# Tail of the expert phase: per-slot variance moved to the Vector engine, final normalisation order and output scatter waits reworked

A Trainium2 kernel in raw Bass, reviewed for correctness before it was run.

## The reference

~~~python
import numpy as np
import jax
import jax.numpy as jnp
def _softmax(x, axis=-1):
    return jax.nn.softmax(x, axis=axis)
def _gelu(x):
    return jax.nn.gelu(x, approximate=True)
def _silu(x):
    return jax.nn.silu(x)
def _sigmoid(x):
    return jax.nn.sigmoid(x)
def _layernorm(x, axis=-1, eps=1e-05):
    m = jnp.mean(x, axis=axis, keepdims=True)
    v = jnp.var(x, axis=axis, keepdims=True)
    return (x - m) / jnp.sqrt(v + eps)
def _scatter_add(tgt, idx, src, axis=0):
    return tgt.at[idx].add(src)
def _segment_sum(src, seg, n):
    return jax.ops.segment_sum(src, seg, n)
kernel_name = 'mk_seq_postln_d1_jaxref_r4_1a34f2'
def setup_inputs(seed: int=0):
    np.random.seed(seed)
    _w = jnp.asarray
    def _L0_attn_setup():
        import jax, jax.numpy as jnp
        import numpy as np
        B, S, D, H = (2, 512, 256, 16)
        DK = D // H
        THETA = 10000.0
        def _rope_tables(seq_len, d_k, theta):
            pos = jnp.arange(seq_len, dtype=jnp.float32)
            dim = jnp.arange(0, d_k, 2, dtype=jnp.float32)
            inv_freq = 1.0 / theta ** (dim / d_k)
            angle = pos[:, None] * inv_freq[None, :]
            angle = jnp.repeat(angle, 2, axis=-1)
            return (jnp.cos(angle), jnp.sin(angle))
        def _apply_rope(x, cos, sin):
            x1 = x[..., ::2]
            x2 = x[..., 1::2]
            x_perm = jnp.stack([-x2, x1], axis=-1).reshape(x.shape)
            return x * cos + x_perm * sin
        key = jax.random.key(seed)
        ks = jax.random.split(key, 5)
        std = np.sqrt(2.0 / (D + D)).astype(np.float32)
        return {'x': jax.random.normal(ks[0], (B, S, D), dtype=jnp.float32), 'Wq': jax.random.normal(ks[1], (D, D), dtype=jnp.float32) * std, 'Wk': jax.random.normal(ks[2], (D, D), dtype=jnp.float32) * std, 'Wv': jax.random.normal(ks[3], (D, D), dtype=jnp.float32) * std, 'Wo': jax.random.normal(ks[4], (D, D), dtype=jnp.float32) * std}
    _L0_attn_in = _L0_attn_setup()
    def _L0_ffn_setup():
        import jax, jax.numpy as jnp
        import numpy as np
        H = 256
        I = 512
        E = 8
        B, S = (2, 1024)
        EPS = 1e-05
        INIT = 0.02
        def _layernorm(x, w, b):
            mu = jnp.mean(x, axis=-1, keepdims=True)
            var = jnp.mean(jnp.square(x - mu), axis=-1, keepdims=True)
            return (x - mu) * jax.lax.rsqrt(var + EPS) * w + b
        key = jax.random.key(seed)
        ks = jax.random.split(key, 9)
        return {'hidden_states': jax.random.normal(ks[0], (B, S, H), jnp.float32), 'ln_w': jnp.ones((H,), jnp.float32), 'ln_b': jnp.zeros((H,), jnp.float32), 'router_w': jax.random.normal(ks[1], (H, E), jnp.float32) * INIT, 'gate_w': jax.random.normal(ks[2], (E, H, I), jnp.float32) * INIT, 'up_w': jax.random.normal(ks[3], (E, H, I), jnp.float32) * INIT, 'down_w': jax.random.normal(ks[4], (E, I, H), jnp.float32) * INIT, 'sh_gate': jax.random.normal(ks[5], (H, I), jnp.float32) * INIT, 'sh_up': jax.random.normal(ks[6], (H, I), jnp.float32) * INIT, 'sh_down': jax.random.normal(ks[7], (I, H), jnp.float32) * INIT}
    _L0_ffn_in = _L0_ffn_setup()
    _d = {'L0_attn_x': _L0_attn_in['x'], 'L0_attn_Wq': _L0_attn_in['Wq'], 'L0_attn_Wk': _L0_attn_in['Wk'], 'L0_attn_Wv': _L0_attn_in['Wv'], 'L0_attn_Wo': _L0_attn_in['Wo'], 'L0_ffn_ln_w': _L0_ffn_in['ln_w'], 'L0_ffn_ln_b': _L0_ffn_in['ln_b'], 'L0_ffn_router_w': _L0_ffn_in['router_w'], 'L0_ffn_gate_w': _L0_ffn_in['gate_w'], 'L0_ffn_up_w': _L0_ffn_in['up_w'], 'L0_ffn_down_w': _L0_ffn_in['down_w'], 'L0_ffn_sh_gate': _L0_ffn_in['sh_gate'], 'L0_ffn_sh_up': _L0_ffn_in['sh_up'], 'L0_ffn_sh_down': _L0_ffn_in['sh_down']}
    _x0 = _d['L0_attn_x']
    _d['L0_attn_x'] = jax.random.normal(jax.random.fold_in(jax.random.key(seed), 1), (4, 1024, 256), dtype=_x0.dtype)
    del _x0
    return _d
def reference(L0_attn_x, L0_attn_Wq, L0_attn_Wk, L0_attn_Wv, L0_attn_Wo, L0_ffn_ln_w, L0_ffn_ln_b, L0_ffn_router_w, L0_ffn_gate_w, L0_ffn_up_w, L0_ffn_down_w, L0_ffn_sh_gate, L0_ffn_sh_up, L0_ffn_sh_down):
    def _L0_attn_ref(x, Wq, Wk, Wv, Wo):
        import jax, jax.numpy as jnp
        import numpy as np
        B, S, D, H = (2, 512, 256, 16)
        DK = D // H
        THETA = 10000.0
        def _rope_tables(seq_len, d_k, theta):
            pos = jnp.arange(seq_len, dtype=jnp.float32)
            dim = jnp.arange(0, d_k, 2, dtype=jnp.float32)
            inv_freq = 1.0 / theta ** (dim / d_k)
            angle = pos[:, None] * inv_freq[None, :]
            angle = jnp.repeat(angle, 2, axis=-1)
            return (jnp.cos(angle), jnp.sin(angle))
        def _apply_rope(x, cos, sin):
            x1 = x[..., ::2]
            x2 = x[..., 1::2]
            x_perm = jnp.stack([-x2, x1], axis=-1).reshape(x.shape)
            return x * cos + x_perm * sin
        seq_len = x.shape[-2]
        def split_heads(t):
            return t.reshape(*t.shape[:-1], H, DK).swapaxes(-3, -2)
        Q = split_heads(jnp.einsum('bsd,od->bso', x, Wq))
        K = split_heads(jnp.einsum('bsd,od->bso', x, Wk))
        V = split_heads(jnp.einsum('bsd,od->bso', x, Wv))
        cos, sin = _rope_tables(seq_len, DK, THETA)
        Q = _apply_rope(Q, cos, sin)
        K = _apply_rope(K, cos, sin)
        scale = 1.0 / np.sqrt(DK).astype(np.float32)
        logits = jnp.einsum('bhnd,bhmd->bhnm', Q, K) * scale
        causal = jnp.tril(jnp.ones((seq_len, seq_len), dtype=bool))
        logits = jnp.where(causal, logits, -jnp.inf)
        probs = jax.nn.softmax(logits, axis=-1)
        attn = jnp.einsum('bhnm,bhmd->bhnd', probs, V)
        attn = attn.swapaxes(-3, -2).reshape(*x.shape[:-1], D)
        return jnp.einsum('bsd,od->bso', attn, Wo)
    def _L0_ffn_ref(hidden_states, ln_w, ln_b, router_w, gate_w, up_w, down_w, sh_gate, sh_up, sh_down):
        import jax, jax.numpy as jnp
        import numpy as np
        H = 256
        I = 512
        E = 8
        B, S = (2, 1024)
        EPS = 1e-05
        INIT = 0.02
        def _layernorm(x, w, b):
            mu = jnp.mean(x, axis=-1, keepdims=True)
            var = jnp.mean(jnp.square(x - mu), axis=-1, keepdims=True)
            return (x - mu) * jax.lax.rsqrt(var + EPS) * w + b
        b, s, h = hidden_states.shape
        normed = _layernorm(hidden_states, ln_w, ln_b)
        xf = normed.reshape(-1, h)
        logits = xf @ router_w
        top_idx = jnp.argmax(logits, axis=-1)
        top_score = jax.nn.sigmoid(jnp.max(logits, axis=-1))
        def body(acc, ew):
            g, u, d, e = ew
            w = jnp.where(top_idx == e, top_score, 0.0)[:, None]
            xe = xf * w
            hmid = jax.nn.silu(xe @ g) * (xe @ u)
            return (acc + hmid @ d, None)
        routed, _ = jax.lax.scan(body, jnp.zeros_like(xf), (gate_w, up_w, down_w, jnp.arange(E)))
        shared = jax.nn.silu(xf @ sh_gate) * (xf @ sh_up) @ sh_down
        moe_out = (routed + shared).reshape(b, s, h)
        return hidden_states + moe_out
    x = L0_attn_x
    x = _layernorm(x + _L0_attn_ref(x, L0_attn_Wq, L0_attn_Wk, L0_attn_Wv, L0_attn_Wo), axis=-1)
    x = _layernorm(x + _L0_ffn_ref(x, L0_ffn_ln_w, L0_ffn_ln_b, L0_ffn_router_w, L0_ffn_gate_w, L0_ffn_up_w, L0_ffn_down_w, L0_ffn_sh_gate, L0_ffn_sh_up, L0_ffn_sh_down), axis=-1)
    return x
_drawn_inputs = setup_inputs
def setup_inputs(seed=0):
    import zlib
    import numpy as np
    out = dict(_drawn_inputs(seed))
    spreads = {'L0_ffn_ln_w': (1.0, 0.6), 'L0_ffn_ln_b': (0.0, 0.8)}
    factors = {'L0_ffn_router_w': 8.0,
     'L0_ffn_gate_w': 8.0,
     'L0_ffn_up_w': 8.0,
     'L0_ffn_down_w': 8.0,
     'L0_ffn_sh_gate': 4.632,
     'L0_ffn_sh_up': 4.541,
     'L0_ffn_sh_down': 4.569}
    for name, (base, spread) in spreads.items():
        noise = np.random.default_rng([zlib.crc32(name.encode()), seed]).standard_normal(out[name].shape)
        drawn = base * np.exp(spread * noise) if base else spread * noise
        out[name] = jnp.asarray(drawn.astype(out[name].dtype))
    for name, factor in factors.items():
        out[name] = (out[name] * factor).astype(out[name].dtype)
    return out
~~~

## The kernel before

This version passed the check below.

Parts that the change does not touch are left out, as marked.

~~~python
from contextlib import ExitStack
import itertools
import concourse.bass as bass
from concourse import mybir
import numpy as np
F32 = mybir.dt.float32
BF16 = mybir.dt.bfloat16
I32 = mybir.dt.int32
ALU = mybir.AluOpType
ACT = mybir.ActivationFunctionType
X = mybir.AxisListType.X
P = 128
BATCH, SEQ, D = 4, 1024, 256
HEADS = 16
DK = D // HEADS
TOKENS = BATCH * SEQ
DC = D // P
BLOCK = 512
BT = BLOCK // P
BLOCKS = TOKENS // BLOCK
TILES = TOKENS // P
SEQ_TILES = SEQ // P
GROUP = 4
GROUPS = HEADS // GROUP
UNITS = BATCH * GROUPS
GD = GROUP * DK
THETA = 10000.0
EPS = 1e-5
NEG = -3.0e38
PARTS = 3
K_PART = [0, 0, 1, 1, 0, 2]
Q_PART = [0, 1, 0, 1, 2, 0]
ROWS = DK * len(K_PART)
ROWS_MAX = ROWS + PARTS
EXPERTS = 8
INNER = 512
IC = INNER // P
REGION = TOKENS + P
HALF = P // 2
SPLITS = 5
FULLS = 31
LISTED = FULLS + SPLITS - 1
SLOTS = FULLS + SPLITS
SPLIT_FROM = 16
RECORD = D + 16
SQUARE = 32
def wait(eng, semaphore, value):
    if not isinstance(value, int) or value > 0:
        eng.wait_ge(semaphore, value)
def stand(eng, marker):
    eng.sem_inc(marker, 1)
class Bufs:
    def __init__(self, nc, ctx):
        self.nc, self.ctx = nc, ctx
    def sb(self, name, shape, dtype=F32):
        return self.ctx.enter_context(self.nc.sbuf_tensor(name, shape, dtype))
    def ps(self, name, shape, dtype=F32):
        return self.ctx.enter_context(self.nc.psum_tensor(name, shape, dtype))
    def sem(self, name):
        return self.ctx.enter_context(self.nc.semaphore(name))
class Unit:
    RING = 3
# ... lines 63 to 74 left out
OWN_STEPS = 8
# ... lines 76 to 111 left out
class Maxima:
    BANKS = 3
    def __init__(self, nc, early, b, scratch, ident):
# ... lines 115 to 137 left out
        self.normed = b.sem("normed")
        self.pool_stood, self.dve_stood = b.sem("pool_stood_a"), b.sem("dve_stood_a")
        self.max_ps = None
    def bank(self, kind, u, n):
# ... lines 142 to 202 left out
    def reduce(self, dve, u, which):
# ... lines 204 to 206 left out
        for n in which:
# ... lines 208 to 211 left out
            if chunk == t // BT and heads == 1:
                wait(dve, self.piece_reduced, self.PIECES * u.i + n - 3)
                stand(dve, self.dve_stood)
                nc.vector.tensor_tensor_reduce(
                    self.masked_out[:, n % 6, :keys], self.bank("piece", u.i, n)[:, :keys],
# ... lines 217 to 228 left out
    def split_neg(self, pool, u):
# ... lines 230 to 234 left out
        wait(pool, self.neg_loaded, 16 * PARTS * u.i)
        stand(pool, self.pool_stood)
        nc.gpsimd.tensor_copy(neg_parts[:, 0], neg_max[:]).then_inc(self.neg_split, 1)
        pool.wait_ge(self.neg_split, n + 1)
        nc.gpsimd.tensor_tensor(neg_rest[:], neg_max[:], neg_parts[:, 0], ALU.subtract).then_inc(self.neg_split, 1)
        pool.wait_ge(self.neg_split, n + 2)
        stand(pool, self.pool_stood)
        nc.gpsimd.tensor_copy(neg_parts[:, 1], neg_rest[:]).then_inc(self.neg_split, 1)
        pool.wait_ge(self.neg_split, n + 3)
# ... lines 244 to 258 left out
def project(nc, io, keep, scratch):
    v_all, m, qk_ps = keep["v_all"], keep["maxima"], keep["qk_ps"]
    first, second = Unit.number(0), Unit.number(1)
    PAIRS = 2 * BLOCKS
    RING = 4
    LATE = 8
# ... lines 265 to 268 left out
    with ExitStack() as ctx:
# ... lines 270 to 294 left out
        stored = [b.sem(f"stored{r}") for r in range(RING)]
        dve_stood, pool_stood = b.sem("dve_stood"), b.sem("pool_stood")
        x_cols = io["x_cols"].rearrange("(c p) t -> p c t", p=P)
        block = ctx.enter_context(nc.Block(no_gpsimd_drain=True))
# ... lines 299 to 493 left out
class Front:
    RANKS = P
    QUAD = 32
    VEC_STEPS = 17
    CONSTS = 15
    def __init__(self, nc, io, keep, scratch, b):
# ... lines 500 to 525 left out
        self.rstd = b.sb("rstd", [P, BT])
        self.minus_half = b.sb("minus_half", [P, BT])
        self.top = b.sb("top", [P, BT])
        self.score = b.sb("score", [P, 2, BT])
# ... lines 530 to 566 left out
        self.row_tails_set, self.sum_tails_set = b.sem("row_tails_set"), b.sem("sum_tails_set")
        self.dve_stood, self.pool_stood = b.sem("dve_stood"), b.sem("pool_stood")
        self.front_ps = self.route_ps = None
    def turn_out(self, dve, u, c):
# ... lines 571 to 575 left out
        self.nc.vector.transpose(self.out_t[:], self.out_sb[:]).then_inc(self.out_turned, 1)
    def normalise(self, dve, u, c):
        if u.i < 0:
            return
# ... lines 580 to 671 left out
    def take_moments(self, dve, i, source):
# ... lines 673 to 675 left out
        self.link(dve, i, last)
        stand(dve, self.dve_stood)
        for t in range(BT):
            last = nc.vector.bn_aggr(self.moments[:, t], self.stats[:, t])
# ... lines 680 to 755 left out
    def make_rstd(self, pool, i, which):
        nc = self.nc
        k = 2 * i + which
        pool.wait_ge(self.moments_made, k + 1)
        stand(pool, self.pool_stood)
        nc.gpsimd.tensor_scalar(self.var_eps[:], self.moments[:, :, 1], EPS, None, ALU.add).then_inc(self.pool_step, 1)
        pool.wait_ge(self.pool_step, k + 1)
        nc.gpsimd.tensor_tensor(self.rstd[:], self.var_eps[:], self.minus_half[:], ALU.pow).then_inc(self.rstd_made, 1)
    def make_consts(self, pool):
        nc = self.nc
        nc.gpsimd.memset(self.minus_half[:], -0.5).then_inc(self.const_step, 1)
        nc.gpsimd.memset(self.ones[:], 1.0).then_inc(self.const_step, 1)
        nc.gpsimd.memset(self.before[:], 1.0).then_inc(self.const_step, 1)
# ... lines 769 to 784 left out
    def fill_tails(self, sp):
        sp.wait_ge(self.const_step, self.CONSTS)
        for e in range(EXPERTS):
            first = slice(e * REGION, e * REGION + P)
            sp.dma_start(self.scratch["rows"][first], self.tail_row[:, :D]).then_inc(self.row_tails_set, 16)
            sp.dma_start(self.scratch["sums"][first], self.tail_row[:]).then_inc(self.sum_tails_set, 16)
    def start_vector(self, dve):
        nc = self.nc
# ... lines 793 to 809 left out
def attend(nc, io, keep, scratch):
    ident, v_all, m, f = keep["ident"], keep["v_all"], keep["maxima"], keep["front"]
    heads_stored, out_copied, out_turned = f.heads_stored, f.out_copied, f.out_turned
    OPEN = {"turn_heads": (UNITS - 2, 8), "times_wo": (UNITS - 2, 9), "norm": (UNITS - 1, 0), "scale": (UNITS - 1, 3),
            "turn_xf": (UNITS - 1, 7), "route": (UNITS - 1, 9)}
    RING = Unit.RING
    steps, places = m.steps, m.places
    STEPS = len(steps)
    DIAGONAL = [s for s, (c, mt, _) in enumerate(steps) if mt >= BT * c]
    k_stack, q_stack, normed = m.k_stack, m.q_stack, m.normed
    with ExitStack() as ctx:
# ... lines 821 to 827 left out
        pv_done = b.sem("pv_done")
        pool_stood = m.pool_stood
        f.front_ps, f.route_ps = m.max_ps[:, :DC], m.max_ps[:, 0]
        block = ctx.enter_context(nc.Block(no_gpsimd_drain=True))
# ... lines 832 to 941 left out
        def _(dve):
            def step(u):
                for s in range(STEPS):
                    if s == 2:
                        f.turn_out(dve, u.ahead(-1), 1)
                    if s == 4:
                        f.normalise(dve, u.ahead(-1), 1)
                    if s == 6:
                        f.turn_out(dve, u, 0)
                    if s == 7:
                        f.normalise(dve, u, 0)
                    if s == OWN_STEPS:
                        m.combine(dve, u.ahead(1))
# ... lines 955 to 974 left out
        def _(pool):
            for r in range(RING):
                nc.gpsimd.memset(v_ones[:, r], 1.0).then_inc(v_filled, 1)
            def group_v(u):
# ... lines 979 to 981 left out
                pool.wait_ge(v_filled, min(u.i + 1, RING))
                stand(pool, pool_stood)
                nc.gpsimd.tensor_copy(v_ones[:, u.slot, :, :, :DK],
                                      v_all[:, u.i].rearrange("p t (h d) -> p t h d", h=GROUP)).then_inc(v_grouped, 1)
            def drop_later_keys(u, s):
                c, mt, n0 = steps[s]
                pool.wait_ge(exp_done, 2 * (STEPS * u.i + s) + 2)
                stand(pool, pool_stood)
                tile = probs[:, s % RING, :, n0:n0 + P]
                nc.gpsimd.affine_select(out=tile, in_=tile, compare_op=ALU.is_ge, fill=0.0, base=0,
# ... lines 992 to 994 left out
                    if s in DIAGONAL:
                        drop_later_keys(u, s)
                    if s == 8:
                        group_v(u.ahead(1))
                    if s == 9:
                        m.split_neg(pool, u.ahead(1))
                        if u.i == 0:
                            pool.wait_ge(m.neg_split, 4 * 2)
                            f.make_consts(pool)
                    if (u.i, s) == OPEN["norm"]:
                        f.make_rstd(pool, 0, 0)
                    if (u.i, s) == OPEN["scale"]:
                        f.make_rstd(pool, 0, 1)
            group_v(Unit.number(0))
            each_unit(step)
def by_batch(eng, step):
    step(0)
    with eng.Fori(1, BATCH - 1) as batch:
        step(batch)
    step(BATCH - 1)
def feed(nc, io, keep, scratch, out):
    ident, wo_t, gate_w, up_w, down_w = keep["ident"], keep["wo_t"], keep["gate"], keep["up"], keep["down"]
    f = keep["front"]
    ROW_RING, SUM_RING = 4, 3
    sh_gate, sh_up, x1, xf_t, place_i = f.sh_gate, f.sh_up, f.x1, f.xf_t, f.place_i
    token, rstd, minus_half, counts = f.token, f.rstd, f.minus_half, f.counts
    region_i, slot_i, ones_e = f.region_i, f.slot_i, f.ones_e
    row_tails_set, sum_tails_set = f.row_tails_set, f.sum_tails_set
    ffn_in, up_done, added = f.ffn_in, f.up_done, f.added
    dve_stood, pool_stood = f.dve_stood, f.pool_stood
    xf_made, xf_t_kept, placed = f.xf_made, f.xf_t_kept, f.placed
    row_made, token_used = f.row_made, f.token_used
    rows_scattered, sums_scattered, row = f.rows_scattered, f.sums_scattered, f.row
    with ExitStack() as ctx:
        b = Bufs(nc, ctx)
        sh_down = b.sb("sh_down_sb", [P, IC, D])
        total = b.sb("total", [P, 2, BT, RECORD])
        silu = b.sb("silu", [P, 2, INNER])
        hidden_t = b.sb("hidden_t", [P, 2, INNER])
        shared_t = b.sb("shared_t", [P, IC, BLOCK])
        region = b.sb("region", [P, EXPERTS])
        last_base = b.sb("last_base", [P, EXPERTS])
        from_start = b.sb("from_start", [P, EXPERTS])
        ceil_i = b.sb("ceil_i", [P, EXPERTS], I32)
        tiles = b.sb("tiles", [P, EXPERTS])
        ends = b.sb("ends", [P, EXPERTS])
        starts = b.sb("starts", [P, EXPERTS])
        slot = b.sb("slot", [P, LISTED])
        begun = b.sb("begun", [P, LISTED, EXPERTS])
        owner = b.sb("owner", [P, LISTED])
        base = b.sb("base", [P, LISTED])
        bases = b.sb("bases", [P, LISTED, EXPERTS])
        owner_i = b.sb("owner_i", [P, LISTED], I32)
        source_i = b.sb("source_i", [P, LISTED], I32)
        odd_ends = b.sb("odd_ends", [P, EXPERTS])
        extra = b.sb("extra", [P, 1])
        half = b.sb("half", [P, 2 * SPLITS])
        half_base = b.sb("half_base", [P, 2 * SPLITS])
        half_owner = b.sb("half_owner", [P, 2 * SPLITS])
        is_extra = b.sb("is_extra", [P, 2 * SPLITS])
        of_extra = b.sb("of_extra", [P, SPLITS - 1, 2])
        half_source_i = b.sb("half_source_i", [P, 2 * SPLITS], I32)
        half_owner_i = b.sb("half_owner_i", [P, 2 * SPLITS], I32)
        rows = b.sb("rows_in", [P, ROW_RING, D])
        sums = b.sb("sums_in", [P, SUM_RING, RECORD])
        rows_t = f.out_sb[:].rearrange("p (o d) -> p o d", o=2)
        target_i = b.sb("target_i", [P, 2], I32)
        final = f.out_t[:].rearrange("p (o d) -> p o d", o=2)
        slot_stats = b.sb("slot_stats", [P, 6])
        slot_moments = b.sb("slot_moments", [P, 2, 2])
        slot_var = b.sb("slot_var", [P, 1])
        slot_rstd = b.sb("slot_rstd", [P, 2])
        front_ps = b.ps("front_ps", [P, DC, BLOCK])
        gate_ps = b.ps("gate_ps", [P, 2, INNER])
        up_ps = b.ps("up_ps", [P, 2, INNER])
        hidden_ps = b.ps("hidden_ps", [P, INNER])
        down_ps = b.ps("down_ps", [P, D])
        table_step, tables_made, sources_made = b.sem("table_step"), b.sem("tables_made"), b.sem("sources_made")
        halves_made = b.sem("halves_made")
        split_turned, split_kept = b.sem("split_turned"), b.sem("split_kept")
        down_copied = [b.sem("down_copied0"), b.sem("down_copied1")]
        down_now = f.x1
        rows_in = [b.sem(f"rows_in{r}") for r in range(ROW_RING)]
        sums_in = [b.sem(f"sums_in{r}") for r in range(SUM_RING)]
        rows_turned, total_zeroed = b.sem("rows_turned"), b.sem("total_zeroed")
        targets_made, slot_stats_made, slot_moments_made = (
            b.sem("targets_made"), b.sem("slot_stats_made"), b.sem("slot_moments_made"))
        slot_var_made, slot_rstd_made, final_made = (
            b.sem("slot_var_made"), b.sem("slot_rstd_made"), b.sem("final_made"))
        out_stored = [b.sem("out_stored0"), b.sem("out_stored1")]
        gate_done, silu_made, hidden_made = b.sem("gate_done"), b.sem("silu_made"), b.sem("hidden_made")
        down_done = b.sem("down_done")
        down_in = b.sem("sh_down_in")
        f.front_ps, f.route_ps = front_ps, hidden_ps
        block = ctx.enter_context(nc.Block(no_gpsimd_drain=True))
        gate_copied, up_copied, act_stood = b.sem("gate_copied"), b.sem("up_copied"), b.sem("act_stood")
        gate_now = f.heads
        up_now = f.res[:].rearrange("p o t d -> p o (t d)").rearrange("p o (c n) -> p o c n", c=DC)
        def block_down(i, t):
            second = t == 1 or (t == BT - 1 and isinstance(i, int) and i == BLOCKS - 1)
            return hidden_ps[:, D:] if second else down_ps[:]
        def is_split(j):
            return SPLIT_FROM <= j < SPLIT_FROM + SPLITS
        def full_of(j):
            return j if j < SPLIT_FROM else j - SPLITS
        def slot_of(w):
            return w if w < SPLIT_FROM else w + SPLITS
        def copies(j):
            return sum(2 if is_split(k) else 1 for k in range(j + 1))
        def weights_free(eng, done, j):
            if is_split(j) or is_split(j - 1) or is_split(j - 2):
                eng.wait_ge(done, TILES + j)
            elif j >= 2:
                eng.wait_ge(done, TILES + j - 1)
        def rows_loads(j):
            return sum(P // SQUARE * (2 if is_split(k) else 1) for k in range(j % ROW_RING, j + 1, ROW_RING))
        def sums_loads(j):
            return sum(2 if is_split(k) else 1 for k in range(j % SUM_RING, j + 1, SUM_RING))
        def slot_down(j):
            return front_ps[:, 1, :D] if j % 2 else down_ps[:]
        @block.sync
        def _(sp):
            sp.dma_start(sh_down[:], io["sh_down"].rearrange("(c p) n -> p c n", p=P)).then_inc(down_in, 16)
            sp.wait_ge(f.heads_stored[0], 16 * GROUP * (UNITS - 1))
            sp.wait_ge(f.heads_stored[1], 16 * GROUP * (UNITS - 1))
            def step(batch):
                if not (isinstance(batch, int) and batch == 0):
                    f.load(sp, 2 * batch + 1, batch, 1)
                if not (isinstance(batch, int) and batch == BATCH - 1):
                    f.load(sp, 2 * batch + 2, batch + 1, 0)
                if isinstance(batch, int) and batch == 0:
                    f.store_heads(sp, Unit.number(UNITS - 1), 1)
                    sp.wait_ge(f.heads_stored[0], 16 * GROUP * UNITS)
                    sp.wait_ge(f.heads_stored[1], 16 * GROUP * UNITS)
            by_batch(sp, step)
            def load_rows(j):
                if j >= SLOTS:
                    return
                if j >= ROW_RING:
                    sp.wait_ge(rows_turned, j - ROW_RING + 1)
                if is_split(j):
# ... lines 1136 to 1151 left out
            def load_sums(j):
                if j >= SLOTS:
                    return
                if j >= SUM_RING:
                    sp.wait_ge(added, TILES + j - SUM_RING + 1)
                    sp.wait_ge(targets_made, j - SUM_RING + 1)
                if is_split(j):
                    for h in range(2):
                        k = 2 * (j - SPLIT_FROM) + h
                        start = sp.value_load(half_source_i[0:1, k:k + 1], min_val=0, max_val=EXPERTS * REGION - P)
                        sp.dma_start(sums[h * HALF:(h + 1) * HALF, j % SUM_RING],
                                     scratch["sums"][bass.ds(start, HALF)]).then_inc(sums_in[j % SUM_RING], 16)
                    return
                w = full_of(j)
                start = sp.value_load(source_i[0:1, w:w + 1], min_val=0, max_val=EXPERTS * REGION - P)
                sp.dma_start(sums[:, j % SUM_RING], scratch["sums"][bass.ds(start, P)]).then_inc(
                    sums_in[j % SUM_RING], 16)
            sp.wait_ge(sources_made, 1)
            for odd in range(2):
# ... lines 1171 to 1175 left out
            for j in range(2):
                load_sums(j)
            for j in range(SLOTS):
                if j + ROW_RING == SPLIT_FROM:
                    sp.wait_ge(halves_made, 1)
# ... lines 1181 to 1183 left out
        def _(pe):
# ... lines 1185 to 1229 left out
            def expert_gate(j):
                if j >= SLOTS:
                    return
                pe.wait_ge(rows_turned, j + 1)
# ... lines 1234 to 1246 left out
            def expert_up(j):
                if j >= SLOTS:
                    return
                pe.wait_ge(hidden_made, TILES + j - 1)
# ... lines 1251 to 1321 left out
            by_batch(pe, step)
            for j in range(SLOTS):
                expert_gate(j + 1)
                turn_split(j)
# ... lines 1326 to 1328 left out
        def _(act):
# ... lines 1330 to 1333 left out
            def copy_gate(j):
                if j >= SLOTS:
                    return
                weights_free(act, gate_done, j)
                if is_split(j):
                    act.wait_ge(halves_made, 1)
                    for h in range(2):
                        k = 2 * (j - SPLIT_FROM) + h
                        e = act.value_load(half_owner_i[0:1, k:k + 1], min_val=0, max_val=EXPERTS - 1)
                        stand(act, act_stood)
                        nc.scalar.copy(gate_now[:, h], gate_w[:, e]).then_inc(gate_copied, 1)
                    return
                w = full_of(j)
                e = act.value_load(owner_i[0:1, w:w + 1], min_val=0, max_val=EXPERTS - 1)
                stand(act, act_stood)
                nc.scalar.copy(gate_now[:, w % 2], gate_w[:, e]).then_inc(gate_copied, 1)
            def keep_split(j):
# ... lines 1351 to 1354 left out
            def copy_down(j):
# ... lines 1356 to 1360 left out
                if j > SPLIT_FROM:
                    act.wait_ge(down_done, TILES + j)
                stand(act, act_stood)
                nc.scalar.copy(down_now[:, 0], down_w[:, e]).then_inc(down_copied[0], 1)
            def load_weights(e):
# ... lines 1366 to 1398 left out
            by_batch(act, step)
            for j in range(SLOTS):
                if j + 1 < SLOTS:
                    copy_down(j)
                    make_silu(BLOCKS, j + 1)
# ... lines 1404 to 1406 left out
        def _(dve):
# ... lines 1408 to 1425 left out
            def turn_rows(j):
                if j >= SLOTS:
                    return
                dve.wait_ge(rows_in[j % ROW_RING], 16 * rows_loads(j))
# ... lines 1430 to 1432 left out
            def copy_up(j):
                if j >= SLOTS:
                    return
                weights_free(dve, up_done, j)
                if is_split(j):
                    for h in range(2):
                        k = 2 * (j - SPLIT_FROM) + h
                        e = dve.value_load(half_owner_i[0:1, k:k + 1], min_val=0, max_val=EXPERTS - 1)
                        stand(dve, dve_stood)
                        nc.vector.tensor_copy(up_now[:, h], up_w[:, e]).then_inc(up_copied, 1)
                    return
                w = full_of(j)
                e = dve.value_load(owner_i[0:1, w:w + 1], min_val=0, max_val=EXPERTS - 1)
                stand(dve, dve_stood)
                nc.vector.tensor_copy(up_now[:, w % 2], up_w[:, e]).then_inc(up_copied, 1)
            count = [0]
# ... lines 1449 to 1482 left out
            def copy_down(j):
# ... lines 1484 to 1487 left out
                if j > SPLIT_FROM:
                    dve.wait_ge(down_done, TILES + j)
                stand(dve, dve_stood)
                nc.vector.tensor_copy(down_now[:, 1], down_w[:, e]).then_inc(down_copied[1], 1)
            def make_halves(part):
# ... lines 1493 to 1513 left out
                    chain(nc.vector.tensor_scalar(half[:], half[:], extra[:], None, ALU.min))
                if part == 4:
                    chain(nc.vector.tensor_tensor(begun[:, :2 * SPLITS], odd_starts[:].unsqueeze(1).to_broadcast(wide),
                                                  half[:].unsqueeze(2).to_broadcast(wide), ALU.is_le))
                    chain(nc.vector.tensor_tensor(bases[:, :2 * SPLITS], begun[:, :2 * SPLITS],
                                                  half_last[:].unsqueeze(1).to_broadcast(wide), ALU.mult))
                    chain(nc.vector.tensor_reduce(half_base[:], bases[:, :2 * SPLITS], X, ALU.max))
                    chain(nc.vector.tensor_reduce(half_owner[:], begun[:, :2 * SPLITS], X, ALU.add))
                if part == 5:
                    chain(nc.vector.tensor_scalar(half_owner[:], half_owner[:], -1.0, 0.0, ALU.add, ALU.max))
                    chain(nc.vector.tensor_copy(of_extra[:, :, 0], base[:, FULLS:]))
                    chain(nc.vector.tensor_scalar(of_extra[:, :, 1], base[:, FULLS:], float(HALF), None, ALU.add))
                    marked = is_extra[:, :2 * SPLITS - 2].rearrange("p (s h) -> p s h", h=2)
                    chain(nc.vector.tensor_tensor(of_extra[:], of_extra[:], marked, ALU.mult))
                if part == 6:
                    pairs = of_extra[:].rearrange("p s h -> p (s h)")
                    chain(nc.vector.tensor_tensor(half_base[:, :2 * SPLITS - 2], half_base[:, :2 * SPLITS - 2], pairs, ALU.add))
                    marked = is_extra[:, :2 * SPLITS - 2].rearrange("p (s h) -> p s h", h=2)
                    chain(nc.vector.tensor_tensor(of_extra[:], marked, owner[:, FULLS:].unsqueeze(2).to_broadcast(
                        [P, SPLITS - 1, 2]), ALU.mult))
                    chain(nc.vector.tensor_tensor(half_owner[:, :2 * SPLITS - 2], half_owner[:, :2 * SPLITS - 2], pairs, ALU.add))
                if part == 7:
                    chain(nc.vector.tensor_copy(half_source_i[:], half_base[:]))
                    nc.vector.tensor_copy(half_owner_i[:], half_owner[:]).then_inc(halves_made, 1)
                    dve.wait_ge(halves_made, 1)
            def block_step(i, odd, batch, nxt, after):
                def front(part):
                    if nxt is not None:
                        part(dve, i + 1, nxt, 1 - odd)
                front(f.add_heads)
                if nxt is not None:
                    times_up(i, 0)
                front(f.norm_first)
                if nxt is not None:
                    times_up(i, 1)
                front(f.scale_second)
                times_up(i, 2)
                times_up(i, 3)
                front(f.shift_second)
                add_shared(i, 0, odd, batch)
                if nxt is None:
                    turn_rows(0)
                add_shared(i, 1, odd, batch)
                if after is not None:
                    f.turn_heads(dve, i + 2, after, odd)
                add_shared(i, 2, odd, batch)
                front(f.choose)
                front(f.make_score)
                add_shared(i, 3, odd, batch)
                if nxt is None:
                    turn_rows(1)
                    times_up(BLOCKS, 0)
                    copy_up(1)
                front(f.find_place)
            def step(batch):
                last = isinstance(batch, int) and batch == BATCH - 1
                block_step(2 * batch, 0, batch, batch, None if last else batch + 1)
                if last:
                    make_tables()
                    dve.wait_ge(tables_made, 1)
                    dve.wait_ge(keep["weights_in"], 16 * 2 * EXPERTS)
                    copy_up(0)
                block_step(2 * batch + 1, 1, batch, *[None if last else batch + 1] * 2)
            def add_sum(j):
                dve.wait_ge(down_done, TILES + j + 1)
                dve.wait_ge(sums_in[j % SUM_RING], 16 * sums_loads(j))
                if j >= 2:
                    dve.wait_ge(out_stored[j % 2], 16 * (j // 2))
                nc.vector.tensor_tensor(final[:, j % 2], slot_down(j), sums[:, j % SUM_RING, :D],
                                        ALU.add).then_inc(added, 1)
                nc.vector.tensor_copy(target_i[:, j % 2:j % 2 + 1],
                                      sums[:, j % SUM_RING, D:D + 1]).then_inc(targets_made, 1)
                dve.wait_ge(added, TILES + j + 1)
                if j >= 1:
                    dve.wait_ge(slot_moments_made, j)
                nc.vector.bn_stats(slot_stats[:], final[:, j % 2]).then_inc(slot_stats_made, 1)
                dve.wait_ge(slot_stats_made, j + 1)
                stand(dve, dve_stood)
                nc.vector.bn_aggr(slot_moments[:, j % 2], slot_stats[:]).then_inc(slot_moments_made, 1)
            def normalise(j):
                dve.wait_ge(slot_rstd_made, j + 1)
                dve.wait_ge(slot_moments_made, j + 1)
                nc.vector.tensor_scalar(final[:, j % 2], final[:, j % 2], slot_moments[:, j % 2, 0:1],
                                        slot_rstd[:, j % 2:j % 2 + 1], ALU.subtract, ALU.mult).then_inc(final_made, 1)
            dve.wait_ge(total_zeroed, 1)
            f.make_score(dve, 0, 0, 0)
            f.turn_heads(dve, 1, 0, 1)
            f.turn_out(dve, Unit.number(UNITS - 1), 1)
            f.normalise(dve, Unit.number(UNITS - 1), 1)
            by_batch(dve, step)
            for j in range(SLOTS):
                turn_rows(j + 2)
                if j + 1 < SLOTS:
                    times_up(BLOCKS, j + 1)
                if j >= 1:
                    normalise(j - 1)
                copy_up(j + 2)
                copy_down(j + 1)
                add_sum(j)
                make_halves(j - 2)
            normalise(SLOTS - 1)
        @block.gpsimd
        def _(pool):
            def scatter_rows(i, odd):
                pool.wait_ge(placed, i + 1)
                pool.wait_ge(row_made, i + 1)
                stand(pool, pool_stood)
                for t in range(BT):
                    nc.gpsimd.indirect_dma_start(
                        scratch["rows"], bass.IndirectOffsetOnAxis(place_i[:, odd, t:t + 1], 0),
                        row[:, odd, t], None).then_inc(rows_scattered[odd], 16)
            def scatter_sums(i, odd, tiles=range(BT)):
                pool.wait_ge(token_used, i + 1)
                for t in tiles:
                    pool.wait_ge(added, BT * i + t + 1)
                    stand(pool, pool_stood)
                    nc.gpsimd.indirect_dma_start(
                        scratch["sums"], bass.IndirectOffsetOnAxis(place_i[:, odd, t:t + 1], 0),
                        total[:, odd, t], None).then_inc(sums_scattered[odd], 16)
            def front(i, odd):
                f.make_rstd(pool, i, 0)
                f.make_rstd(pool, i, 1)
                if not isinstance(i, int) or i >= 2:
                    scatter_sums(i - 2, odd)
                if isinstance(i, int) and i == BLOCKS - 1:
                    scatter_sums(i - 1, 1 - odd, range(BT - 1))
                scatter_rows(i, odd)
            def step(batch):
                front(2 * batch + 1, 1)
                if not (isinstance(batch, int) and batch == BATCH - 1):
                    front(2 * batch + 2, 0)
            def make_slot_rstd(j):
                pool.wait_ge(slot_moments_made, j + 1)
                nc.gpsimd.tensor_scalar(slot_var[:], slot_moments[:, j % 2, 1:2], EPS, None,
                                        ALU.add).then_inc(slot_var_made, 1)
                if j >= 2:
                    pool.wait_ge(final_made, j - 1)
                pool.wait_ge(slot_var_made, j + 1)
                nc.gpsimd.tensor_tensor(slot_rstd[:, j % 2:j % 2 + 1], slot_var[:], minus_half[:, 0:1],
                                        ALU.pow).then_inc(slot_rstd_made, 1)
            def scatter_out(j):
                pool.wait_ge(final_made, j + 1)
                pool.wait_ge(targets_made, j + 1)
                if j >= 1:
                    pool.wait_ge(out_stored[(j - 1) % 2], 16 * ((j - 1) // 2 + 1))
                nc.gpsimd.indirect_dma_start(
                    out, bass.IndirectOffsetOnAxis(target_i[:, j % 2:j % 2 + 1], 0),
                    final[:, j % 2], None).then_inc(out_stored[j % 2], 16)
            nc.gpsimd.memset(total[:, :, :, D:], 0.0).then_inc(total_zeroed, 1)
            pool.wait_ge(row_tails_set, 16 * EXPERTS)
            pool.wait_ge(sum_tails_set, 16 * EXPERTS)
            scatter_rows(0, 0)
            by_batch(pool, step)
            scatter_sums(BLOCKS - 2, 0, range(BT - 1, BT))
            scatter_sums(BLOCKS - 1, 1)
            for j in range(SLOTS):
                if j >= 1:
                    scatter_out(j - 1)
                make_slot_rstd(j)
            scatter_out(SLOTS - 1)
            pool.wait_ge(out_stored[0], 16 * ((SLOTS + 1) // 2))
            pool.wait_ge(out_stored[1], 16 * (SLOTS // 2))
def layer(nc, io, out):
    scratch = {
        "qk": [nc.dram_tensor(f"{n}_parts", [UNITS, PARTS, GD, SEQ], BF16).ap() for n in "qk"],
        "heads": nc.dram_tensor("heads_rows", [UNITS, 2, BLOCK, GD], F32).ap(),
        "rows": nc.dram_tensor("expert_rows", [EXPERTS * REGION, D], F32).ap(),
        "sums": nc.dram_tensor("expert_sums", [EXPERTS * REGION, RECORD], F32).ap(),
    }
    with ExitStack() as ctx:
        b = Bufs(nc, ctx)
        keep = {
            "ident": b.sb("ident", [P, P]),
            "wo_t": b.sb("wo_t", [P, DC, D]),
            "weights_in": b.sem("weights_in"),
            "down_in": b.sem("down_in"),
        }
        with ExitStack() as early_ctx:
            early = Bufs(nc, early_ctx)
            keep["maxima"] = Maxima(nc, early, b, scratch, keep["ident"])
            keep["qk_ps"] = early.ps("qk_ps", [P, 2, 2, BLOCK])
        keep["gate"] = b.sb("gate_sb", [P, EXPERTS, DC, INNER])
        keep["up"] = b.sb("up_sb", [P, EXPERTS, DC, INNER])
        shared = b.sb("v_then_down", [P, TOKENS * D // P])
        keep["v_all"] = shared[:].rearrange("p (u t e) -> p u t e", u=UNITS, t=SEQ_TILES)
        keep["down"] = shared[:].rearrange("p (e c d) -> p e c d", e=EXPERTS, c=IC)
        with ExitStack() as banks_ctx:
            keep["maxima"].max_ps = Bufs(nc, banks_ctx).ps("max_ps", [P, Maxima.BANKS, BLOCK])
            project(nc, io, keep, scratch)
            keep["front"] = Front(nc, io, keep, scratch, b)
            attend(nc, io, keep, scratch)
        feed(nc, io, keep, scratch, out)
_INPUTS = {
    "x": "L0_attn_x", "Wq": "L0_attn_Wq", "Wk": "L0_attn_Wk", "Wv": "L0_attn_Wv", "Wo": "L0_attn_Wo",
    "ln_w": "L0_ffn_ln_w", "ln_b": "L0_ffn_ln_b", "router_w": "L0_ffn_router_w", "gate_w": "L0_ffn_gate_w",
    "up_w": "L0_ffn_up_w", "down_w": "L0_ffn_down_w", "sh_gate": "L0_ffn_sh_gate", "sh_up": "L0_ffn_sh_up",
    "sh_down": "L0_ffn_sh_down",
}
def kernel(**inputs):
    from concourse import bacc
    from concourse.bass_utils import run_bass_kernel_spmd
    arrays = {name: np.ascontiguousarray(inputs[given]) for name, given in _INPUTS.items()}
    shape = arrays["x"].shape
    arrays["x"] = arrays["x"].reshape(TOKENS, D)
    order = rope_order()
    arrays["x_cols"] = np.ascontiguousarray(arrays["x"].T)
    arrays["Wq"] = np.ascontiguousarray(arrays["Wq"][order].T)
    arrays["Wk"] = np.ascontiguousarray(arrays["Wk"][order].T)
    arrays["Wv"] = np.ascontiguousarray(arrays["Wv"].T)
    arrays["Wo"] = np.ascontiguousarray(arrays["Wo"].T)
    arrays["tables"] = rope_tables()
    nc = bacc.Bacc("TRN2", target_bir_lowering=False, num_devices=1)
    io = {name: nc.dram_tensor(f"in_{name}", a.shape, mybir.dt.from_np(a.dtype), kind="ExternalInput").ap()
          for name, a in arrays.items()}
    out = nc.dram_tensor("out", [TOKENS + P, D], F32, kind="ExternalOutput").ap()
# ... lines 1729 to 1732 left out
~~~

## The change

The change shortens the chain that ends each expert slot and the kernel. The epsilon add on the slot variance moves from GpSimd to VectorE, right after `bn_aggr`, into a two-column `slot_var`, so GpSimd only does the `pow`. The second-to-last slot is normalised as soon as its own sum is ready, and the target-index copy moves off the front of `add_sum`. Output scatters no longer wait for the previous scatter to land, since the two `final` buffers and the two `out_stored` semaphores already allow two in flight.

~~~diff
--- before.py
+++ after.py
@@ -1061,9 +1061,9 @@
         target_i = b.sb("target_i", [P, 2], I32)
         final = f.out_t[:].rearrange("p (o d) -> p o d", o=2)
         slot_stats = b.sb("slot_stats", [P, 6])
         slot_moments = b.sb("slot_moments", [P, 2, 2])
-        slot_var = b.sb("slot_var", [P, 1])
+        slot_var = b.sb("slot_var", [P, 2])
         slot_rstd = b.sb("slot_rstd", [P, 2])
         front_ps = b.ps("front_ps", [P, DC, BLOCK])
         gate_ps = b.ps("gate_ps", [P, 2, INNER])
         up_ps = b.ps("up_ps", [P, 2, INNER])
@@ -1580,17 +1580,20 @@
                 if j >= 2:
                     dve.wait_ge(out_stored[j % 2], 16 * (j // 2))
                 nc.vector.tensor_tensor(final[:, j % 2], slot_down(j), sums[:, j % SUM_RING, :D],
                                         ALU.add).then_inc(added, 1)
-                nc.vector.tensor_copy(target_i[:, j % 2:j % 2 + 1],
-                                      sums[:, j % SUM_RING, D:D + 1]).then_inc(targets_made, 1)
                 dve.wait_ge(added, TILES + j + 1)
                 if j >= 1:
                     dve.wait_ge(slot_moments_made, j)
                 nc.vector.bn_stats(slot_stats[:], final[:, j % 2]).then_inc(slot_stats_made, 1)
                 dve.wait_ge(slot_stats_made, j + 1)
                 stand(dve, dve_stood)
                 nc.vector.bn_aggr(slot_moments[:, j % 2], slot_stats[:]).then_inc(slot_moments_made, 1)
+                dve.wait_ge(slot_moments_made, j + 1)
+                nc.vector.tensor_scalar(slot_var[:, j % 2:j % 2 + 1], slot_moments[:, j % 2, 1:2], EPS, None,
+                                        ALU.add).then_inc(slot_var_made, 1)
+                nc.vector.tensor_copy(target_i[:, j % 2:j % 2 + 1],
+                                      sums[:, j % SUM_RING, D:D + 1]).then_inc(targets_made, 1)
             def normalise(j):
                 dve.wait_ge(slot_rstd_made, j + 1)
                 dve.wait_ge(slot_moments_made, j + 1)
                 nc.vector.tensor_scalar(final[:, j % 2], final[:, j % 2], slot_moments[:, j % 2, 0:1],
@@ -1604,14 +1607,16 @@
             for j in range(SLOTS):
                 turn_rows(j + 2)
                 if j + 1 < SLOTS:
                     times_up(BLOCKS, j + 1)
-                if j >= 1:
+                if 1 <= j < SLOTS - 1:
                     normalise(j - 1)
                 copy_up(j + 2)
                 copy_down(j + 1)
                 add_sum(j)
                 make_halves(j - 2)
+                if j == SLOTS - 2:
+                    normalise(j)
             normalise(SLOTS - 1)
         @block.gpsimd
         def _(pool):
             def scatter_rows(i, odd):
@@ -1642,21 +1647,17 @@
                 front(2 * batch + 1, 1)
                 if not (isinstance(batch, int) and batch == BATCH - 1):
                     front(2 * batch + 2, 0)
             def make_slot_rstd(j):
-                pool.wait_ge(slot_moments_made, j + 1)
-                nc.gpsimd.tensor_scalar(slot_var[:], slot_moments[:, j % 2, 1:2], EPS, None,
-                                        ALU.add).then_inc(slot_var_made, 1)
                 if j >= 2:
                     pool.wait_ge(final_made, j - 1)
                 pool.wait_ge(slot_var_made, j + 1)
-                nc.gpsimd.tensor_tensor(slot_rstd[:, j % 2:j % 2 + 1], slot_var[:], minus_half[:, 0:1],
+                stand(pool, pool_stood)
+                nc.gpsimd.tensor_tensor(slot_rstd[:, j % 2:j % 2 + 1], slot_var[:, j % 2:j % 2 + 1], minus_half[:, 0:1],
                                         ALU.pow).then_inc(slot_rstd_made, 1)
             def scatter_out(j):
                 pool.wait_ge(final_made, j + 1)
                 pool.wait_ge(targets_made, j + 1)
-                if j >= 1:
-                    pool.wait_ge(out_stored[(j - 1) % 2], 16 * ((j - 1) // 2 + 1))
                 nc.gpsimd.indirect_dma_start(
                     out, bass.IndirectOffsetOnAxis(target_i[:, j % 2:j % 2 + 1], 0),
                     final[:, j % 2], None).then_inc(out_stored[j % 2], 16)
             nc.gpsimd.memset(total[:, :, :, D:], 0.0).then_inc(total_zeroed, 1)
~~~

## The check

The check is the build for the chip, then a run in the instruction-level simulator with its race detector on. The run must end, and the outputs must be finite and agree with the reference within bounds. The ways it can end:

A. it passes
B. a data race: two accesses to the same memory (SBUF, PSUM or DRAM) that nothing orders, a PSUM bank conflict among them
C. a semaphore race: a wait that different increments can meet, or an increment or clear that is not ordered with a wait and can change what the wait sees
D. deadlock or hang: instructions wait on each other for ever, whether the build finds the cycle, the simulator stops, or the run times out
E. NaN or inf turns up in an output or on the way
F. wrong values: finite, but they differ from the reference by more than the check allows
G. a read of memory that was never written or still holds another tile's data, or an access out of bounds
H. the build refuses the kernel: no space, an operand or instruction that the hardware rules do not allow, or a check of the builder such as low-precision accumulation
I. the chip stops the program with an error

## The review, before the run

**slot_var.** VectorE writes column `j % 2` after `dve.wait_ge(slot_moments_made, j + 1)`, so the read after `bn_aggr` is ordered. GpSimd reads it after `pool.wait_ge(slot_var_made, j + 1)`, with one increment per slot. The column was last read by the `pow` of slot j-2. VectorE has already met `slot_rstd_made >= j-1` in `normalise(j - 2)`, at trip j-1 or earlier. Safe.

**slot_rstd.** GpSimd overwrites column `j % 2` only after `final_made >= j-1`, which means `normalise(j-2)` is done. Safe.

**slot_moments.** Its readers are now all on VectorE. `bn_aggr(j)` runs after `out_stored[j % 2] >= 16 * (j // 2)`, which implies scatter j-2 and so `normalise(j-2)`. Safe.

**target_i and sums.** The copy is later but still follows `sums_in`. `target_i` column reuse is guarded by the `out_stored` wait, the sums ring by `targets_made`, and the scatter by `targets_made >= j+1`. Safe.

**Normalise order, SLOTS = 36.** Trips 1 to 34 run `normalise(0..33)`. The end of trip 34 runs `normalise(34)`, and `normalise(35)` follows the loop. Each slot is normalised once, in order, so the `final_made` counts hold.

**Deadlock.** `normalise(34)` needs `slot_rstd_made >= 35`. GpSimd first runs `scatter_out(33)`, which needs `final_made >= 34` and `targets_made >= 34`, both already given. It then needs `slot_var_made >= 35` from `add_sum(34)`. `times_up(BLOCKS, 35)` was issued earlier in trip 34, so the PE is not starved. No cycle.

**Semaphores.** Scatter j and scatter j-2 share `out_stored[j % 2]`. Scatter j follows `final_made`, then `add_sum(j)`, which waited for scatter j-2. The closing waits are 288 and 288, equal to 18 scatters each. Safe.

**Numerics and build.** The epsilon add is the same fp32 operation, and `pow` is unchanged. `slot_var` grows by 4 bytes per partition. The extra `stand` only increments a marker.

**Least trusted place: the DRAM side of `scatter_out`.** The removed line is `pool.wait_ge(out_stored[(j - 1) % 2], 16 * ((j - 1) // 2 + 1))`. It was the only thing ordering the landing of scatter j-1 before the issue of scatter j. The remaining `final` ring orders j only against j-2.

That is enough for SBUF, but not for `out` if two adjacent slots name the same row. `out` is `[TOKENS + P, D]`, so padding goes to P spare rows. `fill_tails` writes the same `tail_row` block at the start of every expert region, so padding from different experts appears to carry the same spare targets.

A half-tile with r < 64 real tokens would take 64-r tail rows. Slots 16 to 20 are five consecutive split slots, built mostly from such odd halves and surplus halves. Adjacent scatters there may well write a common spare row, with different sources (`final[:, 0]` and `final[:, 1]`).

The Trainium skill's page "DMA: Bandwidth & Descriptors" says that sharing a queue does not order two DMAs' writes; only the completion semaphore does. The returned token rows would still be right, so a value comparison would not show this. A race detector that resolves scattered rows would.

`scatter_rows` issues four scatters with no wait and passed, but its places are distinct per token, so it does not clear this case. The doubt is whether the detector resolves indirect rows or treats one queue as ordered; if it orders the queue, the version passes.

Chances: A 42, B 50, C 2, D 2, E 1, F 1, G 1, H 1, I 0.

Forecast: B

## The result

The version failed with a data race.

~~~text
RaceCondition: Single-core race (core 0)
WRITE(out) without proper synchronization with prior op WRITE(out) that updates out_stored0 to 16, but this WRITE only waited on out_stored0 >= 0. Both are SDMA packets (numbered per (queue, engine) ring, over the whole run, in the order their producers registered them): prior is packet #64 on SWDGE queue 0 (qPoolDynamic) engine 15; current is packet #65 on SWDGE queue 0 (qPoolDynamic) engine 0: different SDMA engines of one queue, and nothing but a waited semaphore orders packets across engines. Remedy: wait the earlier DMA's semaphore before issuing the later one, or keep every packet of one [cut]
Prior Instruction I-17683 :  PL DMACopy out=[dt.float32@out_set:[[256, 4224], [1, 256]]] in=[dt.float32@out_t_set:[[512, 128], [1, 256]], dt.int32@target_i_set:[[2, 128], [1, 1]], R[Pool_last_index_17681]] queue=qPoolDynamic mode=Copy oob_is_err=True cce_op=AluOpType.bypass single_packet=False ant_dge_precooked=False  update:S[out_stored0]+=16
Current Instruction I-17691 :  PL DMACopy out=[dt.float32@out_set:[[256, 4224], [1, 256]]] in=[dt.float32@out_t_set+256:[[512, 128], [1, 256]], dt.int32@target_i_set+1:[[2, 128], [1, 1]], R[Pool_last_index_17689]] queue=qPoolDynamic mode=Copy oob_is_err=True cce_op=AluOpType.bypass single_packet=False ant_dge_precooked=False  update:S[out_stored1]+=16
~~~

## The repair

A later version passed the same check. Against the failing version:

~~~diff
--- before.py
+++ after.py
@@ -1651,18 +1651,20 @@
                 if j >= 2:
                     pool.wait_ge(final_made, j - 1)
                 pool.wait_ge(slot_var_made, j + 1)
                 stand(pool, pool_stood)
                 nc.gpsimd.tensor_tensor(slot_rstd[:, j % 2:j % 2 + 1], slot_var[:, j % 2:j % 2 + 1], minus_half[:, 0:1],
                                         ALU.pow).then_inc(slot_rstd_made, 1)
             def scatter_out(j):
                 pool.wait_ge(final_made, j + 1)
                 pool.wait_ge(targets_made, j + 1)
+                if j >= 1:
+                    pool.wait_ge(out_stored[(j - 1) % 2], 16 * ((j - 1) // 2 + 1))
                 nc.gpsimd.indirect_dma_start(
                     out, bass.IndirectOffsetOnAxis(target_i[:, j % 2:j % 2 + 1], 0),
                     final[:, j % 2], None).then_inc(out_stored[j % 2], 16)
             nc.gpsimd.memset(total[:, :, :, D:], 0.0).then_inc(total_zeroed, 1)
             pool.wait_ge(row_tails_set, 16 * EXPERTS)
             pool.wait_ge(sum_tails_set, 16 * EXPERTS)
             scatter_rows(0, 0)
             by_batch(pool, step)
             scatter_sums(BLOCKS - 2, 0, range(BT - 1, BT))
~~~

## Why

The fault is the removal of these two lines from `scatter_out`:

`if j >= 1:`
`pool.wait_ge(out_stored[(j - 1) % 2], 16 * ((j - 1) // 2 + 1))`

They made GpSimd wait until scatter j-1 had landed before it issued scatter j. Both scatters write the DRAM tensor `out`. Without the lines, the remaining waits are `final_made` and `targets_made`. These say that the SBUF source is ready and nothing about the earlier write to `out`.

The reported pair can be counted out. The prior write brings `out_stored0` to 16, so it is the first scatter on the even semaphore, `scatter_out(0)`. The current write uses `out_t_set+256`, `target_i_set+1` and `out_stored1`, so its j is odd.

It is j = 1. `scatter_out(1)` needs `final_made >= 2`, which `normalise(1)` gives in VectorE's trip 2. In that trip `normalise(j - 1)` stands before `add_sum(j)`. The first VectorE wait on `out_stored0`, in `add_sum(2)` with `16 * (j // 2)` = 16, therefore comes after the increment that released `scatter_out(1)`. Nothing in its past has waited on `out_stored0`, which is the message's "only waited on out_stored0 >= 0".

For j = 3 this would not hold. `normalise(3)` follows `add_sum(2)`, which has already waited for 16. The two `final` buffers thus order scatter j against j-2, and nothing orders it against j-1.

Both DMAs are on `qPoolDynamic`. The message places their packets on engines 15 and 0 and says that only a waited semaphore orders packets across engines. The Trainium skill's page "DMA: Bandwidth & Descriptors" agrees: a shared queue does not order two DMAs, and the full semaphore increment is the ordering an author has.

The repair puts back the two removed lines and changes nothing else. At j = 1 they wait for `out_stored[0] >= 16`, at j = 2 for `out_stored[1] >= 16`, at j = 3 for `out_stored[0] >= 32`. Each scatter now starts after the one before it has fully landed. That is a cure, because the wait orders the two writes themselves.

The other edits stay in the passing version and have nothing to do with the failure: the two-column `slot_var`, the epsilon add on VectorE, the later `target_i` copy, the early `normalise` of slot 34, and the added `stand`.

The evidence does not settle whether slots 0 and 1 wrote a common row of `out`. The message prints the whole tensor, `[[256, 4224], [1, 256]]`, as the destination of both, which could mean that the detector compares whole tensors. Against that, `scatter_rows` issues four scatters into `scratch["rows"]` with no wait between them, and the version before passed with them. That suggests that the detector does tell rows apart, and hence that the two slots did overlap. The lines that compute the full slots' windows and the row numbers stored in the records are left out, so which rows these would be cannot be read.

## On a chip

The ordering is missing on the chip too: the Trainium skill's page "DMA: Bandwidth & Descriptors" says that nothing orders DMAs across the engines, so if two adjacent slots name one row of `out`, either write may land last. Harm follows only if such a row is kept and the two values differ; spare padding rows, or one token written twice with the same value, would do none. Nothing shown says which case holds.

## The review in hindsight

The forecast B was right, and so was the cause. The deciding step was to ask what the removed wait had ordered besides the SBUF buffers: "It was the only thing ordering the landing of scatter j-1 before the issue of scatter j." Noting that the `final` ring reaches only j-2 closed the other route.

The place came out differently. The review expected the conflict among "Slots 16 to 20", through shared spare rows, and reasoned about half-tile padding whose lines are partly left out. The tool reported slots 0 and 1, both before `SPLIT_FROM = 16`; that leaves open whether the later slots share rows too. Counting which wait could reach `scatter_out(1)` would have shown that the first pair already has no ordering: `normalise(1)` precedes `add_sum(2)`, the first wait on `out_stored[0]`. Whether that pair overlaps in rows stays open. The review's own doubt was whether the detector resolves rows or treats one queue as ordered, and the message settles the second half: packets of one queue on different engines are not taken as ordered.

## What to carry to other kernels

Before removing a wait on a DMA's completion, list every memory the DMA touches, the destination as well as the source. A ring of two source buffers with two semaphores, as here, can leave transfer j unordered against j-1, so look for what orders consecutive transfers into one destination. The writes of two DMAs on the same queue are not ordered by the queue, so check whether their written rows can coincide, and where they can, wait for the full increment of the earlier DMA's semaphore.
